# A change to a kernel

A Trainium2 kernel in raw Bass. Each change is traced through the code before it is run; then its result is given, and at the end why.

## The inputs

From the reference program:

~~~python
kernel_name = 'mk_hybrid_d2_jaxref_r8_6a40ac'
~~~

The reference program's inputs, by name, type and shape:

~~~text
L0_attn_a_x: float32 [1, 2048, 128]
L0_attn_a_W_r: float32 [128, 128]
L0_attn_a_W_k: float32 [128, 128]
L0_attn_a_W_v: float32 [128, 128]
L0_attn_a_W_w: float32 [128, 128]
L0_attn_a_W_o: float32 [128, 128]
L0_attn_a_u: float32 [16, 8]
L0_attn_a_tm_r: float32 [128]
L0_attn_a_tm_k: float32 [128]
L0_attn_a_tm_v: float32 [128]
L0_attn_a_tm_w: float32 [128]
L0_attn_a_ln_w: float32 [8]
L0_attn_a_ln_b: float32 [8]
L0_attn_b_W_qkv: float32 [384, 128]
L0_attn_b_W_out: float32 [128, 128]
L0_ffn_Wg: float32 [128, 8]
L0_ffn_bg: float32 [8]
L0_ffn_W1: float32 [8, 128, 256]
L0_ffn_b1: float32 [8, 256]
L0_ffn_W2: float32 [8, 256, 128]
L0_ffn_b2: float32 [8, 128]
L1_attn_a_W_q: float32 [128, 128]
L1_attn_a_W_k: float32 [128, 128]
L1_attn_a_W_v: float32 [128, 128]
L1_attn_a_b_q: float32 [128]
L1_attn_a_b_k: float32 [128]
L1_attn_a_b_v: float32 [128]
L1_attn_b_wq: float32 [128, 1024]
L1_attn_b_wk_down: float32 [128, 64]
L1_attn_b_wv_down: float32 [128, 64]
L1_attn_b_wk_up: float32 [32, 128]
L1_attn_b_wv_up: float32 [32, 128]
L1_attn_b_wo: float32 [1024, 128]
L1_ffn_W1: float32 [128, 512]
L1_ffn_b1: float32 [512]
L1_ffn_W2: float32 [512, 128]
L1_ffn_b2: float32 [128]
L1_ffn_ln_gamma: float32 [128]
L1_ffn_ln_beta: float32 [128]
L1_ffn_Wr: float32 [128, 8]
L1_ffn_br: float32 [8]
~~~

## The kernel

This version passes the check below. Parts that the changes do not touch are left out, as marked.

~~~python
from contextlib import ExitStack
import numpy as np
import concourse.bass as bass
from concourse import mybir
F32 = mybir.dt.float32
BF16 = mybir.dt.bfloat16
I32 = mybir.dt.int32
ALU = mybir.AluOpType
ACT = mybir.ActivationFunctionType
AX = mybir.AxisListType
RADD = bass.bass_isa.ReduceOp.add
P = 128
T = 2048
NT = T // P
CH = 512
NC = T // CH
TPC = CH // P
MASKED = -1.0e30
LOWEST = -3.0e38
class Stage:
    next_ln = None
    tiles_ahead = 0
    def sync(self, sp):
        pass
    def gpsimd(self, g):
        pass
    def tensor(self, pe):
        pass
    def scalar(self, s):
        pass
    def vector(self, v):
        pass
# ... lines 33 to 36 left out
class Chain:
    def __init__(self, eng, sem, base=0):
        self.eng, self.sem, self.base, self.n = eng, sem, base, 0
    def mark(self, ins):
        self.n += 1
        return ins.then_inc(self.sem, 1)
    def wait(self):
        self.eng.wait_ge(self.sem, self.base + self.n)
    def __call__(self, ins):
        self.mark(ins)
        self.wait()
class Kernel:
    def __init__(self, nc, ctx, dram):
        self.nc, self.ctx, self.d = nc, ctx, dram
        self.n_sem = 0
        sb = self.sb
        self.X = sb("X", [P, NT, P])
        self.H = sb("H", [P, NT, P])
        self.HT = sb("HT", [P, 1 + T])
        self.cst = sb("cst", [P, CST_COLS])
        self.gates = sb("gates", [P, NT, 8])
        self.experts_mem = ExpertsMemory(self)
        self.causal_mem = CausalMemory(self)
        self.router_mem = RouterMemory(self)
        self.ident = self.cst[:, 0:P]
# ... lines 62 to 67 stand in the diff
        self.identb = sb("identb", [P, P], BF16)
        self.onesb = sb("onesb", [P, P], BF16)
        self.zerosb = sb("zerosb", [P, 2], BF16)
        self.eps = sb("eps", [P, 1])
        self.PS = ctx.enter_context(nc.psum_tensor("PS", [P, 8, CH], F32))
    def sb(self, name, shape, dt=F32, ctx=None):
        return (ctx or self.ctx).enter_context(self.nc.sbuf_tensor("sb_" + name, shape, dt))
    def sem(self, name):
        self.n_sem += 1
# ... lines 77 to 83 stand in the diff
        self.mv = k.sb("mv", [P, NT, 2])
        self.sd = k.sb("sd", [P, NT])
        self.rstd = k.sb("rstd", [P, NT])
        self.uses = 0
        self.moments = k.sem("ln_moments")
        self.deviation = k.sem("ln_deviation")
        self.normed = k.sem("ln_normed")
        self.turned = k.sem("ln_turned")
        self.ready = k.sem("ln_ready")
        self.steps = k.sem("ln_steps")
class ExpertsMemory:
    def __init__(self, k):
        self.hid = [k.sem(f"hid{b}") for b in range(4)]
        self.hid_used = [k.sem(f"hid_used{b}") for b in range(4)]
        self.out = [k.sem(f"expert{b}") for b in range(2)]
        self.out_used = [k.sem(f"expert_used{b}") for b in range(2)]
        self.ready = k.sem("experts_ready")
        self.hid_count = self.out_count = self.ready_count = 0
class CausalMemory:
    def __init__(self, k):
        self.first = [k.sem(f"first{h}") for h in range(2)]
        self.filled = k.sem("filled")
        self.constants = k.sem("constants")
        self.vproj = k.sem("vproj")
        self.values = k.sem("values")
        self.rests = k.sem("rests")
        self.rounded = k.sem("rounded")
        self.uses = self.first_count = self.constant_count = self.rest_count = self.rounded_count = 0
class RouterMemory:
    def __init__(self, k):
        self.logits = k.sem("logits")
        self.read = k.sem("logits_read")
        self.shifted = k.sem("logits_shifted")
        self.exps = k.sem("router_exps")
        self.steps = k.sem("router_steps")
        self.uses = self.step_count = 0
        self.p = k.sb("rt_p", [P, NT, 8])
        self.a = k.sb("rt_a", [P, NT, 1])
        self.left = k.sb("rt_left", [P, NT, 8])
        self.sel = k.sb("rt_sel", [P, 2, NT, 8])
class LayerNorm(Stage):
    def __init__(self, k, src, dst, dst_t, src_ready, gamma=None, beta=None, banks=(0, 1, 2, 3)):
        self.k, self.src, self.dst, self.dst_t = k, src, dst, dst_t
        self.src_ready, self.gamma, self.beta, self.banks = src_ready, gamma, beta, banks
        self.mem = k.ln_mem
        self.use = self.mem.uses
        self.mem.uses += 1
        self.ready = self.mem.ready
        self.ahead = 0
    def statistics(self, v, n, tiles):
        for i in range(tiles):
            v.bn_stats(self.mem.stats[:, bass.ds(n + i, 1), :], self.src[:, bass.ds(n + i, 1), :]) \
                .then_inc(self.mem.steps, 1)
    def chunk_ready(self, c):
        return self.use * NC + c + 1
    @property
    def all_ready(self):
        return self.use * NC + NC
    def vector(self, v):
        m, first = self.mem, self.use * (NT + 1)
# ... lines 144 to 159 left out
    def tensor(self, pe):
        for c in range(NC):
            if self.banks[c] in self.banks[:c]:
                pe.wait_ge(self.ready, self.chunk_ready(c - 2))
            pe.wait_ge(self.mem.normed, self.chunk_ready(c))
            for i in range(TPC):
                ins = pe.transpose(self.k.PS[:, self.banks[c], i * P:(i + 1) * P], self.dst[:, c * TPC + i, :],
                                   self.k.ident)
            ins.then_inc(self.mem.turned, 1)
    def scalar(self, s):
# ... lines 170 to 172 left out
        for c in range(NC):
            s.wait_ge(m.turned, self.chunk_ready(c))
            out = self.dst_t[:, 1 + c * CH:1 + (c + 1) * CH]
            if self.gamma is None:
                s.activation(out, self.k.bank(self.banks[c]), ACT.Copy).then_inc(m.ready, 1)
            else:
                s.activation(out, self.k.bank(self.banks[c]), ACT.Identity, bias=self.beta,
                             scale=self.gamma).then_inc(m.ready, 1)
class Setup(Stage):
    STEPS = 13
    def __init__(self, k):
        self.k = k
        sb = k.sb
# ... lines 186 to 190 left out
        self.steps = k.sem("setup_steps")
        self.ready = k.sem("setup_ready")
        self.zeroed = k.sem("setup_zeroed")
# ... lines 194 to 210 left out
        k.woutT = sb("woutT", [P, 4, P])
        k.bv = sb("bv", [P, P])
# ... lines 213 to 218 stand in the diff
        sb = lambda n, sh, dt=F32: self.k.sb(n, sh, dt, ctx)
        self.k.wT = sb("wT", [P, 5, P])
        self.k.wvrep = sb("wvrep", [P, 8, P])
        self.rows = sb("rows", [32, P])
# ... lines 223 to 276 left out
    def sync(self, sp):
        sp.dma_start(self.k.X[:, :, :], self.k.d["L0_attn_a_x"][0].rearrange("(n p) d -> p n d", p=P)) \
            .then_inc(self.loaded_x, 16)
        early, rest = self.loads()
        for dst, src in early:
            sp.dma_start(dst, src).then_inc(self.loaded, 16)
        for dst, src in rest:
            sp.dma_start(dst, src).then_inc(self.loaded_rest, 16)
    def gpsimd(self, g):
        k = self.k
        g.memset(k.eps[:, :], 1e-5).then_inc(self.zeroed, 1)
        g.memset(k.onesb[:, :], 1.0).then_inc(self.zeroed, 1)
        g.memset(k.zerosb[:, :], 0.0).then_inc(self.zeroed, 1)
        g.memset(self.wpad[:, :, :, :], 0.0).then_inc(self.zeroed, 1)
        g.memset(k.HT[:, 0:1], 0.0).then_inc(self.zeroed, 1)
    def tensor(self, pe):
        k = self.k
        pe.wait_ge(self.loaded, self.n_loaded)
        for i in range(4):
            ins = pe.transpose(k.PS[:, 4, i * P:(i + 1) * P], self.wraw[:, i, :], k.ident)
        ins.then_inc(self.turned[0], 1)
        pe.transpose(k.PS[:, 5, 0:P], self.wraw[:, 4, :], k.ident)
        pe.transpose(k.PS[:, 5, P:P + 32], self.rows[:, :], k.cst[0:32, 0:32]).then_inc(self.turned[1], 1)
    def scalar(self, s):
        s.wait_ge(self.zeroed, self.n_zeroed)
    def copies(self, v):
        k, ch = self.k, Chain(v, self.steps)
# ... lines 304 to 316 left out
        v.sem_inc(self.ready, 1)
class SetupCopies(Stage):
    def __init__(self, k):
        self.k = k
    def vector(self, v):
        self.k.setup.copies(v)
class LaterWeights(Stage):
    def __init__(self, k):
        self.k, self.setup = k, k.setup
        self.turned = self.setup.turned
        self.copied = [k.sem(f"later_copied{i}") for i in range(2)]
        self.ready = k.sem("later_ready")
# ... lines 329 to 334 left out
    def gpsimd(self, g):
        k, s = self.k, self.setup
        g.wait_ge(s.loaded_rest, s.n_rest)
        g.wait_ge(s.loaded, s.n_loaded)
        g.wait_ge(s.zeroed, s.n_zeroed)
        g.tensor_copy(s.wpad[:, :, :, 0:8], s.wraw[:, 8, :].rearrange("p (g j d) -> p g j d", g=4, j=4)) \
            .then_inc(self.ready, 1)
# ... lines 342 to 352 stand in the diff
                pe.wait_ge(self.copied[n % 2], n // 2)
            for i, a in enumerate(ins_):
# ... lines 355 to 371 left out
    def scalar(self, act):
        k, s = self.k, self.setup
        n = 0
        for _, out in self.groups():
# ... lines 376 to 381 left out
        act.activation(s.wkupT[:, :], k.PS[:, 4, 0:32], ACT.Copy).then_inc(self.copied[0], 1)
        act.activation(s.wvupT[:, :], k.PS[:, 4, 32:64], ACT.Copy).then_inc(self.copied[0], 1)
# ... lines 384 to 389 left out
    def vector(self, v):
        k, s, ch = self.k, self.setup, Chain(v, self.setup.steps, self.setup.STEPS)
        v.wait_ge(s.loaded_rest, s.n_rest)
        split_rows(ch, v, s.row0[:, :, :], s.rowr[:, :, :], s.rowb[:, :, :], k.seed0[:, :, :], k)
        v.wait_ge(self.copied[0], 1)
        for i in range(2):
            for a in range(2):
                ch(v.tensor_copy(k.wqkvT[:, 3 + i, :].rearrange("p (m a) -> p m a", a=2)[:, :, a:a + 1],
                                 k.wqkvT[:, i, :].rearrange("p (m a) -> p m a", a=2)[:, :, 1 - a:2 - a]))
# ... lines 399 to 408 left out
class Perturb:
    def __init__(self, k):
        self.k = k
        sb = k.sb
        self.steps = k.sem("perturb_steps")
        self.ready = k.sem("perturb_ready")
# ... lines 415 to 434 left out
        ch = Chain(g, self.steps)
# ... lines 436 to 476 left out
        ch = Chain(g, self.steps)
# ... lines 478 to 500 left out
        ch = Chain(v, self.rows_split)
# ... lines 502 to 504 left out
    def __init__(self, perturb):
        self.perturb = perturb
    def gpsimd(self, g):
        self.perturb.gpsimd(g)
        g.wait_ge(self.perturb.ready, 16)
    def vector(self, v):
        self.perturb.split_b2(v)
class Rwkv(Stage):
    STEPS0, STEPS = 4, 7
    tiles_ahead = NT - TPC
    def __init__(self, k, ht, ln):
        self.k, self.ht, self.ln = k, ht, ln
        s = lambda n: k.sem("rwkv_" + n)
        self.mixed = s("mixed")
        self.projected = s("projected")
# ... lines 520 to 537 left out
        self.ready = s("ready")
        self.steps = s("steps")
        self.zeroed = s("zeroed")
    def alloc(self, ctx):
        sb = lambda n, sh: self.k.sb("rw_" + n, sh, ctx=ctx)
# ... lines 543 to 631 left out
        ch = Chain(v, self.steps, (NC - 1) * self.STEPS + self.STEPS0)
# ... lines 633 to 670 left out
    def gpsimd(self, g):
        def turn(c):
            for j in range(8):
                b = j % 2
                g.wait_ge(self.taken, c * 5 + 2)
                g.wait_ge(self.vrep_used[b], c * 4 + j // 2 + 1)
                g.wait_ge(self.kv_used[b], c * 4 + j // 2)
                g.tensor_tensor(self.kvj[:, b, :], self.kk[:, :], self.vj[:, b, :], ALU.mult).then_inc(self.kv[b], 1)
        each(g, NC, turn)
# ... lines 680 to 730 left out
    tiles_ahead = NT - TPC
    def __init__(self, k, name, ht, ln, router, w1, w2, b1, seed, func, experts, tiles,
                 needs=(), between=()):
        self.k, self.name, self.ht, self.ln, self.router = k, name, ht, ln, router
# ... lines 735 to 738 left out
        self.hid, self.hid_used, self.out, self.out_used, self.ready = m.hid, m.hid_used, m.out, m.out_used, m.ready
# ... lines 740 to 743 left out
    def alloc(self, ctx):
        self.g = self.k.sb(self.name + "_hidden", [P, 2, self.M, CH], ctx=ctx)
    def tensor(self, pe):
        k, E, M = self.k, self.E, self.M
        uses = E * M // 4
# ... lines 749 to 751 left out
        for sem, val in self.needs:
# ... lines 753 to 788 left out
        uses = E * M // 4
        for sem, val in self.needs:
# ... lines 791 to 828 left out
    def x_ready(self, c):
        return [(self.ready, self.ready0 + c + 1)]
class Router(Stage):
    def __init__(self, k, name, ht, ln, w, bias, top2):
        self.k, self.ht, self.ln, self.w, self.bias, self.top2 = k, ht, ln, w, bias, top2
        m = k.router_mem
        self.logits, self.shifted, self.exps, self.steps, self.read = m.logits, m.shifted, m.exps, m.steps, m.read
        self.nth, self.step0 = m.uses + 1, m.step_count
        m.uses += 1
        m.step_count += 22 if top2 else 6
    def tensor(self, pe):
        k = self.k
        pe.wait_ge(self.ln.ready, self.ln.all_ready)
        for n in range(NT):
            ins = pe.matmul(k.PS[:, 7, n * 8:(n + 1) * 8], self.ht[:, 1 + n * P:1 + (n + 1) * P], self.w,
                            start=True, stop=True)
        ins.then_inc(self.logits, 1)
    def scalar(self, s):
        m = self.k.router_mem
        s.wait_ge(self.shifted, self.nth)
        s.activation(m.p[:, :, :], m.p[:, :, :], ACT.Exp, scale=0.2 if self.top2 else 1.0).then_inc(self.exps, 1)
# ... lines 850 to 852 left out
        k, m, ch = self.k, self.k.router_mem, Chain(v, self.steps, self.step0)
# ... lines 854 to 889 left out
class CausalHeads(Stage):
    tiles_ahead = NT - TPC
    R = 3
    AHEAD = 3
    def __init__(self, k, name, ln, quads, sources, blocks, rows, kheads, value_w, vheads, vdim, scale, wout,
                 scratch, rotate, summed, rate):
        self.k, self.name, self.ln, self.NQ = k, name, ln, quads
        self.sources, self.blocks, self.rows, self.kheads = sources, blocks, rows, kheads
        self.value_w, self.vheads, self.vdim, self.scale = value_w, vheads, vdim, scale
        self.wout, self.scratch, self.rotate, self.summed = wout, scratch, rotate, summed
        self.rate = rate
        self.NP = 1 + max(b[0] for b in blocks[0])
        s = lambda n: k.sem(name + "_" + n)
        if rotate:
            self.table = s("table")
        self.projected = s("projected")
        self.split = s("split")
        self.stored = [s(f"stored{i}") for i in range(len(sources))]
        self.steps = s("steps")
        m, ns = k.causal_mem, len(sources)
        self.first, self.filled, self.constants = m.first, m.filled, m.constants
        self.vproj, self.values, self.rests, self.rounded = m.vproj, m.values, m.rests, m.rounded
# ... lines 912 to 926 left out
        self.ring_full = [s(f"ring_full{b}") for b in range(self.R)]
        self.ring_free = [s(f"ring_free{b}") for b in range(self.R)]
        self.maxima = s("maxima")
        self.max_rows = [s(f"max_rows{b}") for b in range(2)]
        self.scores = [s(f"scores{p}") for p in range(2)]
        self.exps = [s(f"exps{p}") for p in range(2)]
        self.weighted = s("weighted")
        self.moved = s("moved")
        self.normed = s("normed")
        self.ready = s("ready")
        self.units = [(c, kj) for c in range(NC) for kj in range((c + 1) * TPC)]
        self.plan = self.make_plan()
    def alloc(self, ctx):
        sb = lambda n, sh, dt=F32: self.k.sb(self.name + "_" + n, sh, dt, ctx)
        self.Q = sb("Q", [P, 2, 4, self.NP, T], BF16)
        self.K = sb("K", [P, 2, self.kheads, self.NP, T], BF16)
        self.vcols = self.vdim + (0 if self.summed else 1)
        self.V = sb("V", [P, NT, self.vheads, self.vcols])
        self.acc = sb("acc", [P, 4, CH]) if self.summed else None
        self.mp = sb("mp", [P, 2, NC, 4, TPC])
        self.neg = sb("neg", [P, 2, 4, TPC])
        self.negp = sb("negp", [P, 2, 4, 3, TPC], BF16)
        self.negT = sb("negT", [3 * 4 * TPC, 2, P], BF16)
        self.O = sb("O", [P, 2, CH])
        self.On = sb("On", [P, 2, CH])
        self.rec = sb("rec", [P, CH])
        self.sums = None if self.summed else sb("sums", [P, 4 * CH // P])
# ... lines 954 to 962 left out
    def chunk_maxima(self, g, c):
        items = []
        for i in range(TPC):
            for kc in range(c + 1):
                share = 1 if kc < c else TPC // (i + 1)
                items += [("max", g, c, i, kc, tuple(range(j, j + share))) for j in range(0, 4, share)]
        return items
    def make_plan(self):
        n = len(self.units)
        total = self.NQ * n
        items, due = [], []
# ... lines 974 to 977 left out
        def wanted(u):
            late = max(min(d, np.ceil(d - self.rate * max(0, first - self.AHEAD - u))) for first, d in due)
            steady = (due[-1][1] - start) * u / (due[-1][0] - self.AHEAD)
            return int(min(len(items), max(late, start + steady)))
        start = 0
        start = wanted(0)
        steps = [[] for _ in range(total + 7)]
        turn_at = dict((d, (i // NC, i % NC)) for i, (u, d) in enumerate(due))
        up_front, pending = [], []
        done = 0
# ... lines 988 to 998 left out
        relays = []
# ... lines 1000 to 1010 left out
        plan = [(None, it) for it in up_front]
        for u, mine in enumerate(steps):
# ... lines 1013 to 1027 left out
    def unit(self, u):
        g, i = divmod(u, len(self.units))
        c, kj = self.units[i]
        q0 = max(0, kj - c * TPC) * P
        return g, c, kj, q0
# ... lines 1033 to 1056 left out
        ring = 0
        for u, item in self.plan:
# ... lines 1059 to 1070 left out
        k, kind = self.k, item[0]
# ... lines 1072 to 1106 left out
        _, g, c = item
# ... lines 1108 to 1118 left out
        g, c, kj, q0 = self.unit(u)
# ... lines 1120 to 1137 left out
        g, c, kj, q0 = self.unit(u)
        n = self.chunk(g, c)
        last = (c + 1) * TPC - 1
# ... lines 1141 to 1178 left out
        total = self.NQ * len(self.units)
# ... lines 1180 to 1208 left out
    def gpsimd(self, g):
        if not self.summed:
            return
        for u in range(self.NQ * len(self.units)):
            self.add_weights(g, u, 0, slice(0, 3))
    def add_weights(self, eng, u, who, heads):
        quad, c, kj, q0 = self.unit(u)
# ... lines 1216 to 1223 left out
        new, acc = self.PT[:, u % 2, heads, q0:CH], self.acc[:, heads, q0:CH]
# ... lines 1225 to 1233 left out
        k, ch, ns = self.k, Chain(v, self.steps), len(self.sources)
# ... lines 1235 to 1265 left out
        ring = 0
        for u, item in self.plan:
# ... lines 1268 to 1285 left out
    def dve_item(self, v, ch, item, bank, ring):
        k, kind = self.k, item[0]
        b, uses = self.ring_bank(ring)
        free = self.ring_free[b]
        if kind == "max":
# ... lines 1291 to 1296 left out
            if (i, kc, heads[-1]) == (TPC - 1, c, 3):
# ... lines 1298 to 1302 left out
                ch(v.tensor_reduce(neg, self.mp[:, n % 2, 0:c + 1, :, :].rearrange("p k j i -> p j i k"), AX.X, ALU.max,
                                   negate=True))
# ... lines 1305 to 1310 left out
        elif kind == "turn":
            _, g, c = item
# ... lines 1313 to 1316 left out
        elif kind == "sum":
            _, g, c = item
# ... lines 1319 to 1331 left out
        else:
            _, g, c = item
            xc = k.X[:, c * TPC:(c + 1) * TPC, :]
# ... lines 1335 to 1340 left out
    def x_ready(self, c):
        return [(self.ready, c + 1)]
# ... lines 1343 to 1361 left out
    def sync(self, sp):
        ns = len(self.sources)
        heads, rows = self.shape
        sp.wait_ge(self.ln.mem.moments, self.ln.use + 1)
        if self.rotate:
            sp.dma_start(self.tab[:, :, :], self.k.d["rotation"]).then_inc(self.table, 16)
        for c in range(NC):
            cols = slice(c * CH, (c + 1) * CH)
            for i, (w, partner) in enumerate(self.sources):
                sp.wait_ge(self.split, c * ns + i + 1)
                for part in range(3):
                    d = rows // 3
                    sp.dma_start(self.scratch[i, :, part * d:(part + 1) * d, cols],
                                 self.parts[:, i, part, :]).then_inc(self.stored[i], 16)
        for sem in self.stored:
            sp.wait_ge(sem, 16 * self.split_dmas * NC)
        sp.wait_ge(self.constants, self.constants0 + self.n_constants)
        self.load_stacks(sp, 1, slice(0, T), self.stacked[1])
        for u, item in self.plan:
            if item[0] == "turn":
                _, g, c = item
                if c == NC - 1 and 2 <= g + 1 < self.NQ:
                    sp.wait_ge(self.weighted, g * len(self.units))
                    self.load_stacks(sp, g + 1, slice(0, T), self.stacked[(g + 1) % 2])
                n = self.chunk(g, c)
                b, uses = self.ring_bank(self.turned_at(g, c))
                sp.wait_ge(self.ring_free[b], uses + 1)
                for j in range(4):
                    sp.dma_start(self.Q[self.rows:self.rows + 3, g % 2, j, 0, c * CH:(c + 1) * CH],
                                 self.negT[3 * TPC * j:3 * TPC * (j + 1), n % 2, :]).then_inc(self.max_rows[n % 2], 16)
            elif item[0] in ("sums", "reciprocals"):
                n = self.chunk(*item[1:])
                rows = self.O[self.vdim::32, n % 2, :]
                if item[0] == "sums":
                    sp.wait_ge(self.moved, n + 1)
                    sp.dma_start(self.sums[:, :], rows).then_inc(self.sums_in, 16)
# ... lines 1398 to 1403 stand in the diff
        self.k, self.name, self.ln = k, name, ln
        s = lambda n: k.sem(name + "_" + n)
        self.projected = s("projected")
        self.q_ready = s("q_ready")
        self.k_ready = s("k_ready")
        self.vproj = s("vproj")
        self.values = s("values")
        self.tile = s("tile")
        self.scores = s("scores")
        self.maxima = s("maxima")
        self.exps = s("exps")
        self.turned = s("turned")
        self.moved = s("moved")
        self.weighted = s("weighted")
        self.added = s("added")
        self.steps = s("steps")
        self.scale = float(P ** -0.5)
    def alloc(self, ctx):
        sb = lambda n, sh, dt=F32: self.k.sb(self.name + "_" + n, sh, dt, ctx)
# ... lines 1423 to 1428 left out
        self.neg = sb("neg", [P, 2])
        self.sum = sb("sum", [P, 2])
        self.rec = sb("rec", [P, 2])
    def tensor(self, pe):
        k = self.k
        pe.wait_ge(self.ln.ready, self.ln.all_ready)
        def turn(c):
# ... lines 1436 to 1452 left out
        def scores(i, b):
# ... lines 1454 to 1477 left out
        def turn(t):
# ... lines 1479 to 1486 left out
    def scalar(self, s):
        k = self.k
        def turn(c):
# ... lines 1490 to 1496 left out
        def exps(i, b):
# ... lines 1498 to 1512 left out
        def turn(t):
# ... lines 1514 to 1523 left out
    def vector(self, v):
        k = self.k
        def turn(c):
# ... lines 1527 to 1536 left out
        def maxima(i, b, first=0):
            v.wait_ge(self.scores, i + 1)
            v.tensor_reduce(self.neg[:, b:b + 1], k.PS[:, 0:NC, :].rearrange("p c n -> p (c n)"), AX.X, ALU.max,
                            negate=True).then_inc(self.steps, 1)
# ... lines 1541 to 1543 left out
        def add(i, b, later=True):
# ... lines 1545 to 1551 left out
            v.scalar_tensor_tensor(xi, k.PS[:, 6 + b, 0:P], self.rec[:, b:b + 1], xi, ALU.mult, ALU.add) \
                .then_inc(self.added, 1)
        maxima(0, 0, first=1)
        def turn(t, later):
# ... lines 1556 to 1565 left out
        if self.next_ln:
            v.wait_ge(self.added, i)
            self.next_ln.statistics(v, i - 1, 1)
        v.wait_ge(self.weighted, i + 1)
        v.reciprocal(self.rec[:, 1:2], self.sum[:, 1:2]).then_inc(self.steps, 1)
        v.wait_ge(self.steps, 2 * NT)
        v.scalar_tensor_tensor(k.X[:, i, :], k.PS[:, 7, 0:P], self.rec[:, 1:2], k.X[:, i, :], ALU.mult, ALU.add) \
            .then_inc(self.added, 1)
    def x_ready(self, c):
        return [(self.added, (c + 1) * TPC)]
CST_ORDER = N_CST * P
CST_COLS = N_CST * P + 8
def constants():
# ... lines 1579 to 1581 left out
    same = (r[:, None] // 8 == r[None, :] // 8).astype(np.float32)
    c[:, P:2 * P] = same
    c[:, 2 * P:3 * P] = same / 8
    c[:, 3 * P:4 * P] = (r[:, None] // 32 == r[None, :] // 32) & (r[:, None] % 32 == 8)
    c[:, 4 * P:5 * P] = 1.0
    for j in range(8):
# ... lines 1588 to 1593 stand in the diff
    freqs = (np.float32(1.0) / np.float32(10000.0) ** (np.arange(0, 8, 2, dtype=np.float32) / np.float32(8))) \
        .astype(np.float32)
    ang = np.outer(freqs, np.arange(T, dtype=np.float32)).astype(np.float32)
    p = np.arange(P)
    a = ang[(p % 8) // 2]
    sign = np.where(p % 2 == 0, -1.0, 1.0).astype(np.float32)[:, None]
# ... lines 1600 to 1607 left out
def build(nc, d, upto=8, start=0):
    with ExitStack() as ctx:
# ... lines 1610 to 1613 left out
        x_ready = lambda c: [(k.setup.loaded_x, 16)]
        def norm():
            ln = LayerNorm(k, k.X, k.H, k.HT, x_ready)
# ... lines 1617 to 1622 left out
        def experts0(name):
            ln = norm()
# ... lines 1625 to 1631 left out
        def rope_attention():
            ln = norm()
# ... lines 1634 to 1642 left out
        def rwkv():
            stages.append(k.setup)
            ln = norm()
# ... lines 1646 to 1655 left out
        def full_attention():
            ln = norm()
# ... lines 1658 to 1662 left out
        def experts1(name, first):
            with ExitStack() as arena:
                ln = norm()
# ... lines 1666 to 1672 left out
                e = Experts(k, name, k.HT, ln, r, lambda e, m: k.w1[:, e, m * P:(m + 1) * P],
                            lambda e, m: k.w1b[:, e, m, :], lambda e, m: k.b1[:, e, m:m + 1], k.seed1,
                            ACT.Gelu_apprx_tanh, 2, 4, needs=[(perturb.rows_split, 8), (perturb.ready, 16)],
                            between=[inner, r])
                e.alloc(arena)
            stages.append(e)
# ... lines 1679 to 1689 stand in the diff
            return a.x_ready
        makers = [rwkv, lambda: experts0("moe1"), rope_attention, lambda: experts0("moe2"), full_attention,
                  lambda: experts1("ffn1", True), latent_attention, lambda: experts1("ffn2", int(start) == 7)]
        for make in makers[start:int(upto)]:
            x_ready = make()
# ... lines 1695 to 1698 left out
        def _(sp):
            for s in stages:
                s.sync(sp)
            for c in range(NC):
                for sem, val in x_ready(c):
                    sp.wait_ge(sem, val)
                sp.dma_start(out[:, c * TPC:(c + 1) * TPC, :], k.X[:, c * TPC:(c + 1) * TPC, :]) \
                    .then_inc(stored, 16)
            sp.wait_ge(stored, 16 * NC)
        @block.gpsimd
        def _(g):
# ... lines 1710 to 1712 left out
        def _(pe):
# ... lines 1714 to 1716 left out
        def _(act):
# ... lines 1718 to 1720 left out
        def _(v):
            for s in stages:
                s.vector(v)
# ... lines 1724 to 1730 stand in the diff
    nc = bacc.Bacc("TRN2", target_bir_lowering=False, num_devices=1)
    arrays = {f"in_{n}": np.ascontiguousarray(inputs[n]) for n in INPUTS}
    arrays["in_const"] = constants()
    arrays["in_rotation"] = rotation()
    d = {n[3:]: nc.dram_tensor(n, a.shape, F32, kind="ExternalInput").ap() for n, a in arrays.items()}
    d["out"] = nc.dram_tensor("out", (1, T, P), F32, kind="ExternalOutput").ap()
# ... lines 1737 to 1740 left out
~~~

## The check

Each version is built for the chip and then run in the instruction-level simulator with its race detector on. The run must end, and the outputs must be finite and agree with the reference within bounds. A version can fail by a data race, a semaphore race, a deadlock, NaN or inf, wrong values, a read of memory that it has not written, or a refusal by the build. The simulator fills memory that was never written with NaN and refuses most reads of bytes that still belong to an earlier tile. The race detector takes semaphore waits and drains, with what follows from them, as order. Queue order serves between TensorE's matmuls and transposes, except in the row-tile case below; on another engine it does not order a compute instruction's write after an earlier compute instruction's read, whatever the distance. It also counts as data races, when nothing orders them, two engines on one PSUM bank and 32-partition quadrant, reads included; two matmuls from different row tiles of one tiling mode into one bank and quadrant; and two Pool instructions in which different Q7 cores both read or both write the same 16 partitions, the cores being counted from each operand's start partition. A wait on an engine's compute instruction covers its earlier compute instructions. Most reads of SBUF or PSUM bytes last written under another tensor's name are refused, padding included.

## Change 1, to the kernel above

~~~diff
--- before.py
+++ after.py
@@ -62,6 +62,7 @@
         self.group_sum = self.cst[:, P:2 * P]
         self.group_mean = self.cst[:, 2 * P:3 * P]
         self.den_rope = self.cst[:, 3 * P:4 * P]
+        self.den_strip = self.cst[:, 15 * P:16 * P]
         self.ones_col = self.cst[:, 4 * P:4 * P + 32]
         self.mask_qk = sb("mask_qk", [P, P], BF16)
         self.mask_kq = sb("mask_kq", [P, P], BF16)
@@ -77,7 +78,7 @@
         return self.ctx.enter_context(self.nc.semaphore(name))
     def bank(self, b, cols=CH):
         return self.PS[:, b, 0:cols]
-N_CST = 5 + 8 + 2
+N_CST = 5 + 8 + 2 + 1
 class NormMemory:
     def __init__(self, k):
         self.stats = k.sb("stats", [P, NT, 6])
@@ -213,6 +214,7 @@
         k.w3 = sb("w3", [P, 3, P])
         k.wkv = sb("wkv", [P, 2, 64])
         k.wc = sb("wc", [P, 8, 32])
+        k.wkrep = sb("wkrep", [P, 2, 4, 32])
         k.wy = sb("wy", [P, 2, P])
         self.n_zeroed = 5
     def alloc(self, ctx):
@@ -342,11 +344,14 @@
         g.tensor_copy(k.identb[:, :], k.ident).then_inc(self.ready, 1)
         g.tensor_copy(k.mask_qk[:, :], k.cst[:, (5 + 8) * P:(6 + 8) * P]).then_inc(self.ready, 1)
         g.tensor_copy(k.mask_kq[:, :], k.cst[:, (6 + 8) * P:(7 + 8) * P]).then_inc(self.ready, 1)
+        for i in range(2):
+            g.tensor_copy(k.wkrep[:, i, :, :], k.wkv[:, 0, 32 * i:32 * i + 32].rearrange("p (a l) -> p a l", a=1)
+                          .broadcast_to([P, 4, 32])).then_inc(self.ready, 1)
     def tensor(self, pe):
         k, s = self.k, self.setup
         pe.wait_ge(s.loaded_rest, s.n_rest)
         pe.wait_ge(s.ready, 1)
-        pe.wait_ge(self.ready, 4)
+        pe.wait_ge(self.ready, 6)
         n = 0
         for ins_, _ in self.groups():
             if n >= 2:
@@ -1398,6 +1403,419 @@
                 else:
                     sp.wait_ge(self.inverted, n + 1)
                     sp.dma_start(rows, self.rec[:, 0:4 * CH // P]).then_inc(self.sums_out, 16)
+class StripHeads(Stage):
+    tiles_ahead = NT - TPC
+    R = 3
+    AHEAD = 3
+    PTS = 3
+    NQ = 2
+    NS = 3
+    D = 32
+    def __init__(self, k, name, ln, rate):
+        self.k, self.name, self.ln, self.rate = k, name, ln, rate
+        s = lambda n: k.sem(name + "_" + n)
+        self.projected = s("projected")
+        self.q_taken = s("q_taken")
+        self.k_taken = s("k_taken")
+        self.vproj = s("vproj")
+        self.values = s("values")
+        self.zeroed = s("zeroed")
+        self.steps = s("steps")
+        self.ring_full = [s(f"ring_full{b}") for b in range(self.R)]
+        self.ring_free = [s(f"ring_free{b}") for b in range(self.R)]
+        self.negated = s("negated")
+        self.pool_steps = s("pool_steps")
+        self.neg_split = s("neg_split")
+        self.scores = [s(f"scores{p}") for p in range(2)]
+        self.exps = [s(f"exps{p}") for p in range(2)]
+        self.weighted = s("weighted")
+        self.added = s("added")
+        self.moved = s("moved")
+        self.summed = s("summed")
+        self.sums_in = s("sums_in")
+        self.inverted = s("inverted")
+        self.sums_out = s("sums_out")
+        self.normed = s("normed")
+        self.ready = s("ready")
+        self.scale = float(P ** -0.5)
+        self.seq = [(c, g) for c in range(NC) for g in range(self.NQ)]
+        self.units = [(n, kj) for n, (c, g) in enumerate(self.seq) for kj in range((c + 1) * TPC)]
+        self.first = [self.units.index((n, 0)) for n in range(len(self.seq))] + [len(self.units)]
+        self.plan = self.make_plan()
+        self.ring = [it for u, it in self.plan if u is None]
+    def alloc(self, ctx):
+        sb = lambda n, sh, dt=F32: self.k.sb(self.name + "_" + n, sh, dt, ctx)
+        self.Q = sb("Q", [P, self.NQ, T])
+        self.K = sb("K", [P, self.NQ, T])
+        self.V = sb("V", [P, NT, self.NQ, self.D])
+        self.PT = sb("PT", [P, self.PTS, 4, CH])
+        self.acc = sb("acc", [P, 2, 4, CH])
+        self.mp = sb("mp", [P, 2, TPC, 4, NC])
+        self.neg = sb("neg", [P, 2, TPC, 4])
+        self.rest = sb("rest", [P, 2, TPC, 4])
+        self.negp = sb("negp", [P, 2, TPC, P], BF16)
+        self.negT = sb("negT", [P, 2, CH], BF16)
+        self.O = sb("O", [P, 2, CH])
+        self.On = sb("On", [P, 2, CH])
+        self.S = sb("S", [P, self.NS, CH])
+        self.sums = sb("sums", [P, 4 * CH // P])
+        self.rec = sb("rec", [P, 4 * CH // P])
+    def pe_sums(self, kj):
+        return kj % 3 == 0
+    def chunk_maxima(self, n):
+        c, g = self.seq[n]
+        return [("max", n, i, kc, j) for i in range(TPC) for kc in range(c + 1) for j in (2, 3, 0, 1)]
+    def make_plan(self):
+        total, last = len(self.units), len(self.seq)
+        items, due = [], []
+        for n in range(last):
+            items += self.chunk_maxima(n)
+            due.append((self.first[n], len(items)))
+        def wanted(u):
+            late = max(min(d, np.ceil(d - self.rate * max(0, first - self.AHEAD - u))) for first, d in due)
+            return int(min(len(items), max(late, 0)))
+        ends = dict((d, n) for n, (u, d) in enumerate(due))
+        steps = [[] for _ in range(total + 10)]
+        rests = [[] for _ in range(total + 10)]
+        relays = [[] for _ in range(total + 10)]
+        up_front, done = [], wanted(0)
+        for it in items[:done]:
+            up_front.append(it)
+        assert done >= due[0][1]
+        at = 0
+        for n in range(last):
+            if due[n][1] <= done:
+                at = n + 1
+        turn_after = [0] * last
+        for u in range(total):
+            while done < wanted(u + 1):
+                steps[u].append(items[done])
+                done += 1
+                if done in ends:
+                    turn_after[ends[done]] = u + 1
+        for n in range(at, last):
+            rests[min(max(turn_after[n], self.first[n - 1]), self.first[n] - 1)].append(("turn", n))
+        for n in range(last):
+            end = self.first[n + 1] - 1
+            rests[end + 2].append(("sum", n))
+            relays[end + 5].append(("reciprocals", n))
+            rests[end + 7].append(("den", n))
+            rests[end + 8].append(("out", n))
+        plan = [(None, it) for it in up_front]
+        for n in range(at):
+            plan.append((-1, ("split", n)))
+            plan.append((None, ("turn", n)))
+        ring = lambda part: [(None, it) for it in part]
+        for u in range(total + 10):
+            mine = steps[u]
+            a, b = (len(mine) + 3) // 4, (len(mine) + 1) // 2
+            if u < total:
+                plan.append((u, "scores0"))
+            plan += ring(mine[:a])
+            if u < total:
+                plan.append((u, "scores1"))
+            plan += ring(mine[a:b])
+            if 1 <= u <= total:
+                if self.pe_sums(self.units[u - 1][1]):
+                    plan.append((None, ("part", u - 1)))
+                plan.append((u - 1, "weighted"))
+            plan += [(u, it) for it in relays[u]]
+            plan += ring(mine[b:])
+            for it in rests[u]:
+                if it[0] == "turn":
+                    plan.append((u, ("split", it[1])))
+                plan.append((None, it))
+        return plan
+    def bank_of(self, ring):
+        return ring % self.R, ring // self.R
+    def unit(self, u):
+        n, kj = self.units[u]
+        c, g = self.seq[n]
+        return n, c, g, kj, max(0, kj - c * TPC) * P
+    def filled(self, eng, item):
+        b, uses = self.bank_of(self.ring.index(item))
+        eng.wait_ge(self.ring_full[b], uses + 1)
+    def emptied(self, eng, item):
+        b, uses = self.bank_of(self.ring.index(item))
+        eng.wait_ge(self.ring_free[b], uses + 1)
+    def tensor(self, pe):
+        k = self.k
+        for c in range(NC):
+            pe.wait_ge(self.ln.ready, self.ln.all_ready if c else self.ln.chunk_ready(0))
+            if c >= 2:
+                pe.wait_ge(self.q_taken, self.NQ * (c - 1))
+                pe.wait_ge(self.k_taken, self.NQ * (c - 1))
+            h = k.HT[:, 1 + c * CH:1 + (c + 1) * CH]
+            for g in range(self.NQ):
+                w = k.wc[:, 4 * g:4 * g + 4, :].rearrange("p h l -> p (h l)")
+                pe.matmul(k.bank(4 - 4 * (c % 2) + g), w, h, start=True, stop=True).then_inc(self.projected, 1)
+            for g in range(self.NQ):
+                w = k.wkrep[:, g, :, :].rearrange("p j l -> p (j l)")
+                pe.matmul(k.bank(4 - 4 * (c % 2) + 2 + g), w, h, start=True, stop=True).then_inc(self.projected, 1)
+        pe.wait_ge(self.q_taken, self.NQ * (NC - 1))
+        for n in range(NT):
+            at = n % 8 * 64
+            ins = pe.matmul(k.PS[:, 4 + n // 8, at:at + 64], k.HT[:, 1 + n * P:1 + (n + 1) * P], k.wkv[:, 1, :],
+                            start=True, stop=True)
+        ins.then_inc(self.vproj, 1)
+        pe.wait_ge(self.q_taken, self.NQ * NC)
+        pe.wait_ge(self.k_taken, self.NQ * NC)
+        pe.wait_ge(self.values, 1)
+        pe.wait_ge(self.zeroed, 1)
+        ring = 0
+        for u, item in self.plan:
+            if item == "scores0":
+                self.pe_scores(pe, u, 0)
+            elif item == "scores1":
+                self.pe_scores(pe, u, 1)
+            elif item == "weighted":
+                self.pe_weighted(pe, u)
+            elif u is None:
+                b, uses = self.bank_of(ring)
+                if uses:
+                    pe.wait_ge(self.ring_free[b], uses)
+                self.pe_item(pe, item, 5 + b).then_inc(self.ring_full[b], 1)
+                ring += 1
+    def pe_scores(self, pe, u, p):
+        k = self.k
+        n, c, g, kj, q0 = self.unit(u)
+        if p == 0 and kj == 0:
+            self.emptied(pe, ("turn", n))
+        if u:
+            pe.wait_ge(self.exps[p], u)
+        diag = kj >= c * TPC
+        pair = (2 * p, 2 * p + 1)
+        if diag:
+            for j in pair:
+                pe.matmul(k.PS[:, j, q0:q0 + P], k.identb[:, :], k.mask_kq[:, :], start=True, stop=False,
+                          skip_group_check=True)
+        for j in pair:
+            strip = slice(32 * j, 32 * j + 32)
+            pe.matmul(k.PS[:, j, q0:CH], self.K[strip, g, kj * P:(kj + 1) * P],
+                      self.Q[strip, g, c * CH + q0:(c + 1) * CH], start=not diag, stop=False, skip_group_check=True)
+        for j in pair:
+            rows = slice(32 * j, 32 * j + 3)
+            pe.matmul(k.PS[:, j, q0:CH], k.onesb[rows, :], self.negT[rows, n % 2, q0:CH], start=False, stop=True,
+                      skip_group_check=True).then_inc(self.scores[p], 1)
+    def pe_weighted(self, pe, u):
+        k = self.k
+        n, c, g, kj, q0 = self.unit(u)
+        if kj == 0 and n:
+            pe.wait_ge(self.moved, n)
+        for p in range(2):
+            pe.wait_ge(self.exps[p], u + 1)
+        for j in range(4):
+            ins = pe.matmul(k.PS[32 * j:32 * j + 32, 4, q0:CH], self.V[:, kj, g, :], self.PT[:, u % self.PTS, j, q0:CH],
+                            start=(kj == 0), stop=(kj == (c + 1) * TPC - 1))
+        ins.then_inc(self.weighted, 1)
+    def pe_item(self, pe, item, bank):
+        k, kind = self.k, item[0]
+        if kind == "max":
+            _, n, i, kc, j = item
+            c, g = self.seq[n]
+            strip = slice(32 * j, 32 * j + 32)
+            w = CH if kc < c else (i + 1) * P
+            q0 = c * CH + i * P
+            if kc == c:
+                pe.matmul(k.PS[:, bank, w - P:w], k.identb[:, :], k.mask_qk[:, :], start=True, stop=False,
+                          skip_group_check=True)
+            return pe.matmul(k.PS[:, bank, 0:w], self.Q[strip, g, q0:q0 + P], self.K[strip, g, kc * CH:kc * CH + w],
+                             start=kc < c, stop=True, skip_group_check=True)
+        if kind == "turn":
+            n = item[1]
+            pe.wait_ge(self.neg_split, n + 1)
+            for i in range(TPC):
+                ins = pe.transpose(k.PS[:, bank, :].bitcast(BF16)[:, i * P:(i + 1) * P], self.negp[:, n % 2, i, :],
+                                   k.identb[:, :])
+            return ins
+        if kind == "part":
+            u = item[1]
+            n, c, g, kj, q0 = self.unit(u)
+            for p in range(2):
+                pe.wait_ge(self.exps[p], u + 1)
+            for j in range(4):
+                ins = pe.matmul(k.PS[32 * j:32 * j + 32, bank, q0:CH], k.ones_col, self.PT[:, u % self.PTS, j, q0:CH],
+                                start=True, stop=True)
+            return ins
+        n = item[1]
+        c, g = self.seq[n]
+        if kind == "sum":
+            pe.wait_ge(self.added, self.pool_adds(self.first[n + 1]))
+            for j in range(4):
+                ins = pe.matmul(k.PS[32 * j:32 * j + 32, bank, self.acc0(c):CH], k.ones_col,
+                                self.acc[:, n % 2, j, self.acc0(c):CH], start=True, stop=True)
+            return ins
+        if kind == "den":
+            pe.wait_ge(self.sums_out, 16 * (n + 1))
+            return pe.matmul(k.bank(bank), k.den_strip, self.S[:, n % self.NS, :], start=True, stop=True)
+        pe.wait_ge(self.normed, n + 1)
+        for i in range(TPC):
+            ins = pe.matmul(k.PS[:, bank, i * P:(i + 1) * P], self.On[:, n % 2, i * P:(i + 1) * P], k.wy[:, g, :],
+                            start=True, stop=True)
+        return ins
+    def acc0(self, c):
+        return P if c == 0 else 0
+    def pool_adds(self, u):
+        return sum(not self.pe_sums(kj) for _, kj in self.units[:u])
+    def scalar(self, s):
+        k = self.k
+        for c in range(NC):
+            for g in range(self.NQ):
+                s.wait_ge(self.projected, 2 * self.NQ * c + g + 1)
+                s.activation(self.Q[:, g, c * CH:(c + 1) * CH], k.bank(4 - 4 * (c % 2) + g), ACT.Copy) \
+                    .then_inc(self.q_taken, 1)
+        s.wait_ge(self.vproj, 1)
+        s.activation(self.V[:, :, :, :].rearrange("p n g d -> p (n g d)"), k.PS[:, 4:6, :].rearrange("p b n -> p (b n)"),
+                     ACT.Copy).then_inc(self.values, 1)
+        total, ring = len(self.units), 0
+        for u, item in self.plan:
+            if item == "scores1":
+                self.act_exps(s, u)
+                n, kj = self.units[u]
+                if kj == 0 and n:
+                    self.act_move(s, n - 1)
+            elif u is None:
+                if item[0] == "turn":
+                    b, uses = self.bank_of(ring)
+                    s.wait_ge(self.ring_full[b], uses + 1)
+                    s.activation(self.negT[:, item[1] % 2, :], k.PS[:, 5 + b, :].bitcast(BF16)[:, 0:CH], ACT.Copy) \
+                        .then_inc(self.ring_free[b], 1)
+                ring += 1
+        self.act_move(s, len(self.seq) - 1)
+    def act_exps(self, s, u):
+        k = self.k
+        n, c, g, kj, q0 = self.unit(u)
+        if u >= self.PTS:
+            s.wait_ge(self.weighted, u - self.PTS + 1)
+            s.wait_ge(self.added, self.pool_adds(u - self.PTS + 1))
+        for p in range(2):
+            s.wait_ge(self.scores[p], 2 * (u + 1))
+            s.activation(self.PT[:, u % self.PTS, 2 * p:2 * p + 2, q0:CH], k.PS[:, 2 * p:2 * p + 2, q0:CH], ACT.Exp,
+                         scale=self.scale).then_inc(self.exps[p], 1)
+    def act_move(self, s, n):
+        s.wait_ge(self.weighted, self.first[n + 1])
+        if n >= 2:
+            s.wait_ge(self.normed, n - 1)
+        s.activation(self.O[:, n % 2, :], self.k.bank(4), ACT.Copy).then_inc(self.moved, 1)
+    def gpsimd(self, g):
+        g.wait_ge(self.ln.ready, self.ln.all_ready)
+        g.memset(self.negp[:, :, :, :], 0.0).then_inc(self.zeroed, 1)
+        ch = Chain(g, self.pool_steps)
+        for u, item in self.plan:
+            if item == "weighted":
+                self.pool_add(g, u)
+            elif item[0] == "split" and u is not None:
+                self.pool_split(g, ch, item[1])
+    def pool_add(self, g, u):
+        n, c, quad, kj, q0 = self.unit(u)
+        if self.pe_sums(kj):
+            return
+        if kj == 1 and n >= 2:
+            self.filled(g, ("sum", n - 2))
+        if self.pool_adds(u):
+            g.wait_ge(self.added, self.pool_adds(u))
+        for p in range(2):
+            g.wait_ge(self.exps[p], u + 1)
+        new, acc = self.PT[:, u % self.PTS, :, q0:CH], self.acc[:, n % 2, :, q0:CH]
+        if kj == 1:
+            g.tensor_copy(acc, new).then_inc(self.added, 1)
+        else:
+            g.tensor_tensor(acc, acc, new, ALU.add).then_inc(self.added, 1)
+    def pool_split(self, g, ch, n):
+        part = lambda r: self.negp[:, n % 2, :, :].rearrange("p i (j r) -> p i j r", r=32)[:, :, :, r]
+        neg, rest = self.neg[:, n % 2, :, :], self.rest[:, n % 2, :, :]
+        g.wait_ge(self.zeroed, 1)
+        g.wait_ge(self.negated, n + 1)
+        if n >= 2:
+            self.filled(g, ("turn", n - 2))
+        ch(g.tensor_copy(part(0), neg))
+        ch(g.tensor_tensor(rest, neg, part(0), ALU.subtract))
+        ch(g.tensor_copy(part(1), rest))
+        g.tensor_tensor(part(2), rest, part(1), ALU.subtract).then_inc(self.neg_split, 1)
+    def vector(self, v):
+        k = self.k
+        for c in range(NC):
+            for g in range(self.NQ):
+                v.wait_ge(self.projected, 2 * self.NQ * c + self.NQ + g + 1)
+                v.tensor_copy(self.K[:, g, c * CH:(c + 1) * CH], k.bank(4 - 4 * (c % 2) + 2 + g)).then_inc(self.k_taken, 1)
+        ring = 0
+        for u, item in self.plan:
+            if u is None:
+                b, uses = self.bank_of(ring)
+                if item[0] != "turn":
+                    v.wait_ge(self.ring_full[b], uses + 1)
+                    self.dve_item(v, item, 5 + b, ring)
+                ring += 1
+            elif item[0] == "reciprocals":
+                n = item[1]
+                v.wait_ge(self.sums_in, 16 * (n + 1))
+                if n:
+                    v.wait_ge(self.sums_out, 16 * n)
+                v.reciprocal(self.rec[:, :], self.sums[:, :]).then_inc(self.inverted, 1)
+    def dve_item(self, v, item, bank, ring):
+        k, kind = self.k, item[0]
+        b, uses = self.bank_of(ring)
+        free = self.ring_free[b]
+        if kind == "max":
+            _, n, i, kc, j = item
+            c, g = self.seq[n]
+            w = CH if kc < c else (i + 1) * P
+            v.tensor_reduce(self.mp[:, n % 2, i, j:j + 1, kc], k.PS[:, bank, 0:w], AX.X, ALU.max).then_inc(free, 1)
+            if (i, kc, j) == (TPC - 1, c, 1):
+                for back in range(self.R):
+                    bb, used = self.bank_of(ring - back)
+                    v.wait_ge(self.ring_free[bb], used + 1)
+                if n >= 2:
+                    v.wait_ge(self.neg_split, n - 1)
+                v.tensor_reduce(self.neg[:, n % 2, :, :], self.mp[:, n % 2, :, :, 0:c + 1], AX.X, ALU.max, negate=True) \
+                    .then_inc(self.negated, 1)
+            return
+        if kind == "part":
+            n, c, g, kj, q0 = self.unit(item[1])
+            if kj == 0:
+                if n >= self.NS:
+                    self.filled(v, ("den", n - self.NS))
+                v.tensor_copy(self.S[:, n % self.NS, :], k.bank(bank)).then_inc(free, 1)
+            else:
+                self.emptied(v, ("part", item[1] - 3))
+                v.tensor_tensor(self.S[:, n % self.NS, q0:CH], self.S[:, n % self.NS, q0:CH], k.PS[:, bank, q0:CH], ALU.add) \
+                    .then_inc(free, 1)
+            return
+        n = item[1]
+        c, g = self.seq[n]
+        if kind == "sum":
+            a0, kjs = self.acc0(c), range((c + 1) * TPC)
+            self.emptied(v, ("part", self.first[n] + max(kj for kj in kjs if self.pe_sums(kj))))
+            v.tensor_tensor(self.S[:, n % self.NS, a0:CH], self.S[:, n % self.NS, a0:CH], k.PS[:, bank, a0:CH], ALU.add) \
+                .then_inc(free, 1)
+            v.wait_ge(free, uses + 1)
+            v.sem_inc(self.summed, 1)
+        elif kind == "den":
+            v.wait_ge(self.moved, n + 1)
+            if n >= 2:
+                self.filled(v, ("out", n - 2))
+            v.tensor_tensor(self.On[:, n % 2, :], self.O[:, n % 2, :], k.bank(bank), ALU.mult).then_inc(free, 1)
+            v.wait_ge(free, uses + 1)
+            v.sem_inc(self.normed, 1)
+        else:
+            xc = k.X[:, c * TPC:(c + 1) * TPC, :]
+            v.tensor_tensor(xc, xc, k.bank(bank).rearrange("p (n d) -> p n d", n=TPC), ALU.add).then_inc(free, 1)
+            if g == self.NQ - 1:
+                v.wait_ge(free, uses + 1)
+                v.sem_inc(self.ready, 1)
+                if c < NC - 1 and self.next_ln:
+                    self.next_ln.statistics(v, c * TPC, TPC)
+    def x_ready(self, c):
+        return [(self.ready, c + 1)]
+    def sync(self, sp):
+        for u, item in self.plan:
+            if u is not None and item[0] == "reciprocals":
+                n = item[1]
+                rows = self.S[0::32, n % self.NS, :]
+                sp.wait_ge(self.summed, n + 1)
+                sp.dma_start(self.sums[:, :], rows).then_inc(self.sums_in, 16)
+                sp.wait_ge(self.inverted, n + 1)
+                sp.dma_start(rows, self.rec[:, :]).then_inc(self.sums_out, 16)
 class FullHead(Stage):
     tiles_ahead = NT - 1
     def __init__(self, k, name, ln):
@@ -1588,6 +2006,7 @@
         c[:, (5 + j) * P:(6 + j) * P] = same * (r[None, :] % 8 == j)
     c[:, 13 * P:14 * P] = np.where(r[None, :] > r[:, None], MASKED, 0.0)
     c[:, 14 * P:15 * P] = np.where(r[:, None] > r[None, :], MASKED, 0.0)
+    c[:, 15 * P:16 * P] = (r[:, None] // 32 == r[None, :] // 32) & (r[:, None] % 32 == 0)
     c[:, CST_ORDER:] = 8 - np.arange(8)
     return c
 def rotation():
@@ -1679,11 +2098,7 @@
             return e.x_ready
         def latent_attention():
             ln = norm()
-            qb = [(0, 0, 0, 2), (0, 64, 0, 1), (1, 0, 0, 3)]
-            kb = [(0, 0, 0, 1), (0, 32, 0, 2), (1, 0, 2, 1), (1, 32, 1, 1), (1, 64, 0, 1)]
-            sources = [(k.wc[:, 4 * g:4 * g + 4, :].rearrange("p h l -> p (h l)"), None) for g in range(2)]
-            a = CausalHeads(k, "latent", ln, 2, sources + [(k.wkv[:, :, :].rearrange("p a l -> p (a l)"), None)], (qb, kb), 96, 1,
-                            k.wkv[:, 1, :], 2, 32, float(P ** -0.5), k.wy, d["latent_parts"], False, True, 4.5)
+            a = StripHeads(k, "latent", ln, 5.0)
             with ExitStack() as arena:
                 a.alloc(arena)
             stages.append(a)
@@ -1724,7 +2139,6 @@
 def scratch(nc, d):
     d["b2_scratch"] = nc.dram_tensor("b2_scratch", (2 * P,), F32).ap()
     d["rope_parts"] = nc.dram_tensor("rope_parts", (2, 16, 3 * 8, T), BF16).ap()
-    d["latent_parts"] = nc.dram_tensor("latent_parts", (3, 4, 3 * 32, T), BF16).ap()
 def kernel(**inputs):
     import concourse.bacc as bacc
     from concourse.bass_utils import run_bass_kernel_spmd
~~~

### Trace

1. Hunks.
   - `den_strip` is column block 15 of `cst`, and `N_CST` becomes 16.
   - `k.wkrep` is [P,2,4,32] fp32, 1 KiB, filled by two Pool copies. The PE wait on `later_ready` goes 4 → 6.
   - `StripHeads` replaces `CausalHeads` for the latent stage. It uses banks 0-3 for scores, 4 for the output, 5-7 as a ring, and the new tiles Q, K, V, PT, acc, mp, neg, rest, negp, negT, O, On, S, sums, rec.
   - `constants()` fills block 15, and the `latent_parts` scratch is gone.

2. Constants and weights. 16 blocks end at `CST_ORDER` = 2048, and block 15 is its last. `den_strip[r,c]` is 1 for the same 32-strip with r%32==0, so it broadcasts row 0 of each strip. Does Pool read `k.wkv` before it is written? Its wait on all loads covers a DMA fill. The lines that fill `wkv` are left out. Six increments (one for wpad, three constants, two wkrep) match the wait of 6.

3. Projection. For even c, Q goes to banks 4,5 and K to 6,7; for odd c, 0,1 and 2,3. c=1 waits for `all_ready`, so the LayerNorm reads of 0-3 are over. c=2 waits for `q_taken`, `k_taken` ≥ 2, which is c=0 taken. V goes to banks 4,5 after `q_taken` ≥ 6, which covers c=2. 16 tiles × 64 = 1024 columns, the two banks that ACT copies. PE then waits for 8, 8, `values` and `zeroed`.

4. Plan numbers. Units per n are 4,4,8,8,12,12,16,16, so `first` = 0,4,8,16,24,36,48,64,80. Maxima accumulate to 16,32,64,96,144,192,256,320. With rate 5, `wanted(0)` takes the largest of 16, 27, 39, 31, 39, 27, 31, 15, so 39. Hence `at` = 2 and only turns 0 and 1 are up front, one per slot of `negT`. The last rest is 79+8 = 87, below 90.

5. Is negT overwritten while still read? Turn n is placed no earlier than u=`first[n-1]`, after scores1 of that u. PE therefore issues every n-2 score before the transposes, and ACT waits for their `ring_full`. The latest maxima finish in step first[n]-4, so the turn fits by first[n]-3. This suspicion closes.

6. Row tiles. Bank j gets the mask matmul (K=128), then strip j (K=32), then rows 32j..32j+2. Two different row tiles of one mode never share a score bank. A ring bank changes j only after `pe.wait_ge(self.ring_free[b], uses)`. The mask starts the bank and clears its bits; the strip with start=False adds on 128 columns and overwrites the rest, as the Trainium skill's PSUM page gives for clear bits.

7. mp and neg. n=2 writes mp slot 0 that the negate of n=0 read, and DVE queue order does not order that. The negate stands after ring item 15. Item 16 frees its bank after it, PE waits for that before item 19, and DVE waits for `ring_full` of 19; n=2 begins at item 32. RAW into the negate: the three-bank wait includes its own last reduce, which covers earlier ones. The neg slot waits for `neg_split` ≥ n-1.

8. Pool split. part(r) is [P,4,4], as is neg. The Chain orders the first three operations. The final read of rest reaches n+2 through `neg_split` → PE turn → `filled(g, ("turn", n - 2))`, which also frees negp. The transpose output is 512 bf16, dense and aligned, with rows 32j+r, matching `onesb[rows, :]`.

9. PT and acc. exps u≥3 waits for `weighted` ≥ u-2 and `pool_adds(u-2)`. Part(u) precedes weighted(u) on PE, so its read is covered. For c=0, acc starts at kj=1, column 128, and `acc0` = 128; for c≥1, kj=1 has q0=0. acc reuse waits for sum n-2, placed at first[n-1]+1. The columns read were all written.

10. S. Part kj=0 copies 512 columns; kj=3 waits for part u-3 to be freed. For c=0 the parts are 0 and 3, and the sum waits for part 3. For n=3, kj=0 waits for den 0, placed at u=10 while unit 16 is later. The DMA read waits for `summed`, the write back for `inverted`, and den for `sums_out`. rec waits for 16n before reuse. S rows 1..31 of each strip are finite, so the zero weights are safe.

11. O, On, X. Move n waits for `normed` ≥ n-1: for n=2, at u=16, den 0 is at 10. weighted with kj=0 waits for `moved`. On waits for out n-2. X from g=0 to g=1: den(n+1)'s `v.wait_ge(free, uses + 1)` comes after out(n) and covers it. ACT's last move follows the loop, while den 7 is at 86; nothing circular.

12. Does the mix of Pool split, adds and DVE negate lock up? Split n waits for `negated`, whose maxima all stand earlier in the plan. The scores before it need adds only up to u-3, issued earlier on Pool. The negate needs split n-2, earlier still. The chain descends. `ring_free` is raised by ACT and DVE, but PE serialises each use of a bank.

13. Group flags. `pe_weighted` stops only on columns 384:512 in the last trip. The bits still accumulate correctly from the start over all 512, and the Trainium skill says the last flag changes nothing in hardware. How the simulator treats the unstopped columns is not shown.

14. Space. Q 16 + K 16 + V 4 + PT 24 + acc 16 + S 6 + O/On 8 + small ones is under 100 KiB. The old Q alone took 64 KiB. The permanent growth is 1.5 KiB, and the whole total cannot be formed. Arena bytes are each written before their reads, and memset of negp waits for `all_ready`.

15. Numerics. exp(scale·(s−max)) uses unscaled maxima with a three-part bf16 split. Keys and values follow g, queries follow heads 4g+j, and wy uses g.

16. Weighing. No fault follows from the printed lines. The riskiest access is ACT's write of negT while scores of n-2 might read it, closed by the turn's placement and `s.wait_ge(self.ring_full[b], uses + 1)`. The unseen filling of `wkv` is the remaining risk. The forecast is a pass.

Verdict before the run: it passes the check (chance of passing: 75 in 100).

### Result

The version passed the check. It also gave the right result on a Trainium2 chip.

## Why change 1 passed

A near version failed with a data race:

~~~text
RaceCondition: Single-core race (core 0)
WRITE(sb_latent_negp) without proper synchronization with prior op READ(sb_rope_On) which is PE instruction #3017, but this WRITE is only synchronized with PE instructions through #121.
Prior Instruction I-5748 :  PE Matmult wait:S[rope_normed]>=15 out=[dt.float32@PS_set+3584:[[4096, 128], [1, 128]]] in=[dt.float32@sb_woutT_set+384:[[512, 128], [1, 128]], dt.float32@sb_rope_On_set:[[1024, 128], [1, 128]]] start_tensor_calc=True stop_tensor_calc=True tile_size=(128, 128) tile_position=(0, 0) 
[cut]
~~~

From that version to this one (the hunks that bear on the fault; 10 others are left out):

~~~diff
--- before.py
+++ after.py
@@ -1698,4 +1699,5 @@
         s.activation(self.O[:, n % 2, :], self.k.bank(4), ACT.Copy).then_inc(self.moved, 1)
     def gpsimd(self, g):
+        g.wait_ge(self.ln.ready, self.ln.all_ready)
         g.memset(self.negp[:, :, :, :], 0.0).then_inc(self.zeroed, 1)
         ch = Chain(g, self.pool_steps)
~~~

The place most easily broken is Pool's first write in the reused arena. That memset of `negp` depends on no result of the latent stage. `g.wait_ge(self.ln.ready, self.ln.all_ready)` keeps it right. ACT raises `ready` after `s.wait_ge(m.turned, self.chunk_ready(c))`, and PE raises `turned` on the latent LayerNorm's transposes, which stand after all rope matmuls in its queue. By the check's rule, a wait on an engine's compute instruction covers its earlier compute instructions, so the old reads of `sb_rope_On` are ordered before the write.

The near version lacked that line. Its message names this pair: WRITE(`sb_latent_negp`) against READ(`sb_rope_On`) by PE #3017, with the write synchronized only through #121. `negp` took bytes of a released tile, and nothing made Pool wait for its last reader. The Pool hunk is the one that orders it.

The other new tiles are first written behind latent work: Q and K behind `projected`, PT behind `scores`, acc behind `exps`.

The ten other hunks of the near diff are not printed, and the message concerns none of them. Three S slots matter separately: with two, DVE's part for unit 8 (plan step 9) would wait for `den` 0 (step 10), which PE issues later through the same three-bank ring. A deadlock there is likely.

The trace in hindsight. Step 14 holds the deciding line, "memset of negp waits for `all_ready`", but in one clause: it asks whether arena bytes are written before they are read, not whether an old reader has finished, and gives no chain from ACT through PE. Step 16 names negT as riskiest; its ordering holds, yet the near run broke at `negp`. Recounted and right: `wanted(0)` = 39, den 0 at step 10, permanent growth 1.5 KiB. The run settles for the checker the doubts on unstopped columns (step 13), the `wkv` fill (step 2, left-out lines) and the unformed space total; the right result on the chip speaks for the values there.

To carry over. When a raw Bass stage allocates from a reused arena, take each engine's first write there, above all a memset that needs no input, and find the wait or drain that orders it after the last readers and writers of the released tiles, on its own engine as well as on every other, DMAs included.
